# A change to a kernel

A Trainium2 kernel in raw Bass. Each change is traced through the code before it is run; then its result is given, and at the end why.

## The inputs

From the reference program:

~~~python
kernel_name = 'mk_sandwich_d1_jaxref_r4_cc52a4'
_drawn_inputs = setup_inputs
def setup_inputs(seed: int=0):
    np.random.seed(seed)
    _w = jnp.asarray
    def _L0_attn_setup():
        import jax, jax.numpy as jnp
        import numpy as np
        import math
        D_MODEL = 256
        NUM_HEADS = 16
        key = jax.random.key(seed)
        k1, k2, k3 = jax.random.split(key, 3)
        B, S = (2, 512)
        x = jax.random.normal(k1, (B, S, D_MODEL), dtype=jnp.float32)
        W_kqv = jax.random.normal(k2, (D_MODEL, 3 * D_MODEL), dtype=jnp.float32) * (1.0 / math.sqrt(D_MODEL))
        m = jax.random.normal(k3, (NUM_HEADS, 1, 1), dtype=jnp.float32)
        return {'x': x, 'W_kqv': W_kqv, 'm': m}
    _L0_attn_in = _L0_attn_setup()
    def _L0_ffn_setup():
        import jax, jax.numpy as jnp
        import numpy as np
        D_IN, D_HID = (256, 1024)
        def _ternary(key, shape):
            return jax.random.randint(key, shape, -1, 2).astype(jnp.float32)
        def _tlin(x, w, s):
            return jnp.einsum('bsi,oi->bso', x, w) * s
        key = jax.random.key(seed)
        ks = jax.random.split(key, 12)
        inv = lambda fan: 1.0 / np.sqrt(fan).astype(np.float32)
        return {'x': jax.random.normal(ks[0], (4, 512, D_IN), dtype=jnp.float32), 'w1_w': _ternary(ks[1], (D_HID, D_IN)), 'w1_s': jax.random.uniform(ks[2], (D_HID,), dtype=jnp.float32) * inv(D_IN), 'w2_w': _ternary(ks[3], (D_HID, D_IN)), 'w2_s': jax.random.uniform(ks[4], (D_HID,), dtype=jnp.float32) * inv(D_IN), 'h1_w': _ternary(ks[5], (D_HID, D_HID)), 'h1_s': jax.random.uniform(ks[6], (D_HID,), dtype=jnp.float32) * inv(D_HID), 'h2_w': _ternary(ks[7], (D_HID, D_HID)), 'h2_s': jax.random.uniform(ks[8], (D_HID,), dtype=jnp.float32) * inv(D_HID), 'w3_w': _ternary(ks[9], (D_IN, D_HID)), 'w3_s': jax.random.uniform(ks[10], (D_IN,), dtype=jnp.float32) * inv(D_HID)}
    _L0_ffn_in = _L0_ffn_setup()
    _d = {'L0_attn_x': _L0_attn_in['x'], 'L0_attn_W_kqv': _L0_attn_in['W_kqv'], 'L0_attn_m': _L0_attn_in['m'], 'L0_ffn_w1_w': _L0_ffn_in['w1_w'], 'L0_ffn_w1_s': _L0_ffn_in['w1_s'], 'L0_ffn_w2_w': _L0_ffn_in['w2_w'], 'L0_ffn_w2_s': _L0_ffn_in['w2_s'], 'L0_ffn_h1_w': _L0_ffn_in['h1_w'], 'L0_ffn_h1_s': _L0_ffn_in['h1_s'], 'L0_ffn_h2_w': _L0_ffn_in['h2_w'], 'L0_ffn_h2_s': _L0_ffn_in['h2_s'], 'L0_ffn_w3_w': _L0_ffn_in['w3_w'], 'L0_ffn_w3_s': _L0_ffn_in['w3_s']}
    _x0 = _d['L0_attn_x']
    _d['L0_attn_x'] = jax.random.normal(jax.random.fold_in(jax.random.key(seed), 1), (2, 2048, 256), dtype=_x0.dtype)
    del _x0
    return _d
def setup_inputs(seed=0):
    import zlib
    import numpy as np
    out = dict(_drawn_inputs(seed))
    spreads = {}
    factors = {}
    for name, (base, spread) in spreads.items():
        noise = np.random.default_rng([zlib.crc32(name.encode()), seed]).standard_normal(out[name].shape)
        drawn = base * np.exp(spread * noise) if base else spread * noise
        out[name] = jnp.asarray(drawn.astype(out[name].dtype))
    for name, factor in factors.items():
        out[name] = (out[name] * factor).astype(out[name].dtype)
    return out
~~~

## The kernel

This version passes the check below. Parts that the changes do not touch are left out, as marked.

~~~python
import concourse.bass as bass
from concourse import mybir
from contextlib import ExitStack
F32 = mybir.dt.float32
F32R = mybir.dt.float32r
BF16 = mybir.dt.bfloat16
ALU = mybir.AluOpType
ACT = mybir.ActivationFunctionType
AX = mybir.AxisListType
RMAX = bass.bass_isa.ReduceOp.max
B, S, D = 2, 2048, 256
H = 16
HD = D // H
HID = 1024
P = 128
TB = 512
NT = TB // P
BLOCKS = B * S // TB
QB = S // TB
ST = S // P
DC = D // P
HC = HID // P
GH = 4
HG = H // GH
GROUPS = B * HG
VW = 32
EPS = 1e-5
SCORE_SCALE = 1.0 / D ** 0.5
R_MIX = 3 * HD
R_CUT = R_MIX + 2 * QB
R_ALL = R_CUT + 2
HALF = 64
MASK = -1.0e30
LOADS = 4 * GH + 2
STORES = 2 * 2 * DC + HG
RAMPS = GH
def load_ramp(eng, env, u):
    for h in range(GH):
        row = HALF * (h % 2) + R_MIX
        eng.dma_start(env["ks"][u][h // 2][row:row + 2 * QB + 2, :].bitcast(F32), env["ramp_r"][:, :].bitcast(F32)).then_inc(env["ramp_set"][u], 16)
def load_heads(eng, env, n, u, heads):
    kst, qst, loaded = env["kst"], env["qst"], env["loaded"][u]
    for h in heads:
        k, q, base = env["ks"][u][h // 2], env["qs"][u][h // 2], HALF * (h % 2)
        eng.dma_start(k[base:base + HD, :].bitcast(F32), kst[n * GH + h, 0:HD, :]).then_inc(loaded, 16)
        eng.dma_start(k[base + HD:base + R_MIX, :].bitcast(F32), kst[n * GH + h, :, :]).then_inc(loaded, 16)
        eng.dma_start(q[base:base + HD, :].bitcast(F32), qst[n * GH + h, HD:2 * HD, :]).then_inc(loaded, 16)
        eng.dma_start(q[base + HD:base + R_CUT, :].bitcast(F32), qst[n * GH + h, :, :]).then_inc(loaded, 16)
def load_values(eng, env, n, u):
    for half in range(2):
        rows = slice(half * S // 2, (half + 1) * S // 2)
        eng.dma_start(env["vg"][u][:, half * ST // 2:(half + 1) * ST // 2, :],
                      env["vs"][n, rows, :].rearrange("(t p) c -> p t c", p=P)).then_inc(env["loaded"][u], 16)
STATS = 3
def layernorm_stats(nc, dve, x_of, st, mv, done, base):
    for t in range(NT):
        last = nc.vector.bn_stats(st[:, t, :], x_of(t))
    last.then_inc(done, 1)
    dve.wait_ge(done, base + 1)
    dve.sem_inc(done, 1)
    for t in range(NT):
        last = nc.vector.bn_aggr(mv[:, t, :], st[:, t, :])
    last.then_inc(done, 1)
def inverse_deviation(nc, pool, mv, tmp, rs, env, done, base):
    nc.gpsimd.tensor_tensor(tmp[:, :], mv[:, :, 1], env["eps"][:, :], ALU.add).then_inc(done, 1)
    pool.wait_ge(done, base + 1)
    nc.gpsimd.tensor_tensor(rs[:, :], tmp[:, :], env["neg_half"][:, :], ALU.pow).then_inc(done, 1)
def stage_projections(nc, env):
    consts, kst, qst, vs = env["consts"], env["kst"], env["qst"], env["vs"]
    x, w_kqv, m = env["x"], env["w_kqv"], env["m"]
    with ExitStack() as ctx:
        def sb(name, shape, dt=F32):
            return ctx.enter_context(nc.sbuf_tensor(f"qkv_{name}", shape, dt))
        def bank(name, shape=(P, TB)):
            return ctx.enter_context(nc.psum_tensor(f"qkv_{name}", list(shape), F32))
        def sem(name):
            return ctx.enter_context(nc.semaphore(f"qkv_{name}"))
# ... lines 78 to 129 left out
        def _(sp):
# ... lines 131 to 141 left out
            def store_blocks(b, ii, last=False):
                for u in range(2):
# ... lines 144 to 146 left out
                    for c in range(DC):
                        heads = slice(b * H + c * (P // HD), b * H + (c + 1) * (P // HD))
                        for stack, src in ((kst, (kqh, kql)), (qst, (kql, kqh))):
                            chunk = c if stack is kst else DC + c
                            for k, part in enumerate(src):
                                sp.dma_start(stack[heads, k * HD:(k + 1) * HD, cols],
                                             part[u][:, chunk, :].bitcast(F32)).then_inc(stored[u], 16)
                    sp.wait_ge(v_done, 2 * g + 4)
                    for hg in range(HG):
                        dst = vs[b * HG + hg, cols, :].rearrange("(t p) c -> p t c", p=P)
                        sp.dma_start(dst, vt[u][:, :, hg * GH:(hg + 1) * GH, :].rearrange("p t h c -> p t (h c)")).then_inc(stored[u], 16)
                    if not last:
                        sp.wait_ge(stored[u], 16 * STORES * (b * QB // 2 + ii + 1))
                        sp.sem_inc(out_free, 1)
# ... lines 161 to 176 left out
            def one(g, u, load):
                pool.wait_ge(stats, STATS * g + STATS)
                inverse_deviation(nc, pool, mv[u], tmp[u], rs[u], env, rstd, 2 * g)
                if load:
                    pool.wait_ge(xn_done, g + 1)
                    pool.dma_start(xs[u][:, :, :], x_blocks[g + 2]).then_inc(x_in[u], 16)
            with pool.Fori(0, BLOCKS // 2 - 1) as r:
                for u in range(2):
                    one(2 * r + u, u, True)
            for u in range(2):
                one(BLOCKS - 2 + u, u, False)
        @block.vector
        def _(dve):
            for u in range(2):
                last = nc.vector.memset(vt[u][:, :, :, :], 0.0)
            last.then_inc(v_ones, 1)
            dve.wait_ge(v_ones, 1)
            for u in range(2):
                last = nc.vector.memset(vt[u][:, :, :, HD:HD + 1], 1.0)
            last.then_inc(v_ones, 1)
            dve.sem_inc(xl_done, DC)
            dve.sem_inc(kql_done, 2 * DC)
            dve.wait_ge(w_in, 48)
            dve.wait_ge(w_hi_done, 1)
            nc.vector.tensor_tensor(w_lo[:, :, :], w_raw[:, :, :], w_hi[:, :, :].bitcast(F32), ALU.subtract).then_inc(w_lo_done, 1)
            nc.vector.tensor_copy(env["ident_b"][:, :], ident)
            nc.vector.tensor_copy(env["mask_kq"][:, :], consts[:, P:2 * P])
            nc.vector.tensor_copy(env["mask_qk"][:, :], consts[:, 2 * P:3 * P])
            dve.wait_ge(ramp_in, 16)
            nc.vector.tensor_copy(env["ramp_r"][:, :], ramp[:, :]).then_inc(ramp_done, 1)
            nc.vector.tensor_copy(m_hi[:, :], m_col[:, :]).then_inc(m_done, 1)
            dve.wait_ge(m_done, 1)
            nc.vector.tensor_tensor(m_lo[:, :], m_col[:, :], m_hi[:, :].bitcast(F32), ALU.subtract).then_inc(m_done, 1)
            dve.wait_ge(m_done, 2)
            nc.vector.tensor_scalar(m_a[:, :], sel[:, 0:QB], m_hi[:, :].bitcast(F32), None, ALU.mult).then_inc(m_done, 1)
            dve.wait_ge(m_done, 3)
            nc.vector.scalar_tensor_tensor(m_b[:, :], sel[:, QB:2 * QB], m_lo[:, :], m_a[:, :], ALU.mult, ALU.add).then_inc(m_done, 1)
            dve.wait_ge(m_done, 4)
            nc.vector.tensor_copy(m_wide[:, :, :], m_b[:, :].unsqueeze(2).broadcast_to([P, QB, TB])).then_inc(m_done, 1)
            def find_stats(g, u):
                dve.wait_ge(x_in[u], 8 * (g - u) + 16)
                layernorm_stats(nc, dve, lambda t: xs[u][:, t, :], st[u], mv[u], stats, STATS * g)
            def normalise(g, u):
                dve.wait_ge(rstd, 2 * g + 2)
                for t in range(NT):
                    last = nc.vector.tensor_scalar(xn[u][:, t, :], xs[u][:, t, :], mv[u][:, t, 0:1], rs[u][:, t:t + 1],
                                                   ALU.subtract, ALU.mult)
                last.then_inc(xn_done, 1)
            def x_lo(g, u):
                for c in range(DC):
                    dve.wait_ge(xh_done, DC * g + c + 1)
                    nc.vector.tensor_tensor(xl[u][:, c, :], ps_x[c][:, :], xh[u][:, c, :].bitcast(F32), ALU.subtract).then_inc(xl_done, 1)
            def kq_lo(g, u, c):
                dve.wait_ge(kqh_done, 2 * DC * g + c + 1)
                nc.vector.scalar_tensor_tensor(kql[u][:, c, :], ps_kq[c][:, :], 1.0 if c < DC else SCORE_SCALE,
                                               kqh[u][:, c, :].bitcast(F32), ALU.mult, ALU.subtract).then_inc(kql_done, 1)
            def body(g, u, more):
                if more:
                    find_stats(g + 1, 1 - u)
                dve.wait_ge(out_free, g + 1)
                kq_lo(g, u, 0)
                if more:
                    normalise(g + 1, 1 - u)
                for c in range(1, 2 * DC):
                    kq_lo(g, u, c)
                if more:
                    x_lo(g + 1, 1 - u)
            find_stats(0, 0)
            normalise(0, 0)
            x_lo(0, 0)
            with dve.Fori(0, BLOCKS // 2 - 1) as r:
                for u in range(2):
                    body(2 * r + u, u, True)
            body(BLOCKS - 2, 0, True)
            body(BLOCKS - 1, 1, False)
        @block.scalar
        def _(act):
            act.wait_ge(w_in, 48)
            nc.scalar.activation(w_hi[:, :, :], w_raw[:, :, :], ACT.Copy).then_inc(w_hi_done, 1)
            act.wait_ge(v_ones, 2)
            act.sem_inc(v_done, 2)
            def x_hi(g, u):
                for c in range(DC):
                    act.wait_ge(x_t, DC * g + c + 1)
                    nc.scalar.activation(xh[u][:, c, :], ps_x[c][:, :], ACT.Copy).then_inc(xh_done, 1)
            def body(g, u, more):
                act.wait_ge(out_free, g + 1)
                for c in range(2 * DC):
                    act.wait_ge(kq_ps, 2 * DC * g + c + 1)
                    nc.scalar.activation(kqh[u][:, c, :], ps_kq[c][:, :], ACT.Copy,
                                         scale=1.0 if c < DC else SCORE_SCALE).then_inc(kqh_done, 1)
                if more:
                    x_hi(g + 1, 1 - u)
                for v in range(2):
                    act.wait_ge(v_ps, 2 * g + v + 1)
                    nc.scalar.activation(vt[u][:, 2 * v:2 * v + 2, :, 0:HD],
                                         ps_v[v][:, :, :].rearrange("p t (h d) -> p t h d", d=HD), ACT.Copy).then_inc(v_done, 1)
            x_hi(0, 0)
            with act.Fori(0, BLOCKS // 2 - 1) as r:
                for u in range(2):
                    body(2 * r + u, u, True)
            body(BLOCKS - 2, 0, True)
            body(BLOCKS - 1, 1, False)
        @block.tensor
        def _(pe):
            def turn(g, u):
                pe.wait_ge(xn_done, g + 1)
                for c in range(DC):
                    pe.wait_ge(xl_done, DC * g + c + 1)
                    for t in range(NT):
                        last = nc.tensor.transpose(ps_x[c][:, t * P:(t + 1) * P], xn[u][:, t, c * P:(c + 1) * P], ident)
                    last.then_inc(x_t, 1)
            def body(g, u, more):
                pe.wait_ge(xl_done, DC * g + 2 * DC)
                for c in range(2 * DC):
                    pe.wait_ge(kql_done, 2 * DC * g + c + 1)
                    n = 0
                    for k in range(DC):
                        for w, xx in ((w_hi, xh), (w_hi, xl), (w_lo, xh)):
                            last = nc.tensor.matmul(ps_kq[c][:, :], w[:, k, c * P:(c + 1) * P], xx[u][:, k, :],
                                                    start=(n == 0), stop=(n == 3 * DC - 1))
                            n += 1
                    last.then_inc(kq_ps, 1)
                if more:
                    turn(g + 1, 1 - u)
                for v in range(2):
                    pe.wait_ge(v_done, 2 * g + v + 1)
                    for j in range(2):
                        n = 0
                        for k in range(DC):
                            for w, xx in ((w_hi, xh), (w_hi, xl), (w_lo, xh)):
                                last = nc.tensor.matmul(ps_v[v][:, j, :], xx[u][:, k, (2 * v + j) * P:(2 * v + j + 1) * P],
                                                        w[:, k, 2 * D:3 * D], start=(n == 0), stop=(n == 3 * DC - 1))
                                n += 1
                    last.then_inc(v_ps, 1)
            turn(0, 0)
            pe.wait_ge(w_lo_done, 1)
            with pe.Fori(0, BLOCKS // 2 - 1) as r:
                for u in range(2):
                    body(2 * r + u, u, True)
            body(BLOCKS - 2, 0, True)
            body(BLOCKS - 1, 1, False)
def last_stores_landed(eng, env):
    for u in range(2):
        eng.wait_ge(env["stored"][u], 16 * STORES * (BLOCKS // 2))
MAX_UNITS = [(t, p, c, e) for t in range(ST) for p in range(GH // 2) for c in range(t // NT + 1) for e in range(2)]
STEPS = [(i, j) for i in range(QB) for j in range(NT * (i + 1))]
PER_STEP = len(MAX_UNITS) // len(STEPS)
LEAD = 80
RING = 3
P_SLOTS = 4
CUTS = 2 * GH
def first_step(i):
    return NT * i * (i + 1) // 2
def max_events(first, last):
    ends = [sum(GH * NT * (i + 1) for i in range(b + 1)) for b in range(QB)]
    out = []
    for at in range(first, last, PER_STEP):
        events = []
        for k in range(at, at + PER_STEP):
            events.append(("max", MAX_UNITS[k]))
            if k + 1 in ends:
                events.append(("finish", ends.index(k + 1)))
        if at in ends:
            events.append(("cut", ends.index(at)))
        out.append(events)
    return out
def prologue_schedule():
    return [(what, arg, 0) for events in max_events(0, LEAD) for what, arg in events]
def group_schedule(more):
    own, ahead = max_events(LEAD, len(MAX_UNITS)), max_events(0, LEAD)
    out = []
    for s, (i, j) in enumerate(STEPS):
        out.append(("scores", s, 0))
        if s < len(own):
            out += [(what, arg, 0) for what, arg in own[s]]
        else:
            if s == len(own):
                out.append(("cut", QB - 1, 0))
            if more:
                out += [(what, arg, 1) for what, arg in ahead[s - len(own)]]
        if s:
            if s - 1 == first_step(STEPS[s - 1][0]) and s > 1:
                out.append(("turn", STEPS[s - 1][0] - 1, 0))
            out.append(("values", s - 1, 0))
    return out + [("values", len(STEPS) - 1, 0), ("turn", QB - 1, 0)]
def ring_events(schedule):
    return [x for x in schedule if x[0] in ("max", "cut", "turn")]
UNITS_PROLOGUE = len(ring_events(prologue_schedule()))
UNITS_GROUP = len(ring_events(group_schedule(True)))
RING_START = RING + (-UNITS_PROLOGUE) % RING
assert UNITS_GROUP % RING == 0 and LEAD + len(STEPS) * PER_STEP == len(MAX_UNITS) + LEAD
def q_of(n):
    return RING_START + UNITS_PROLOGUE + UNITS_GROUP * n
def stage_attention(nc, env):
    att, loaded, ramp_set = env["att"], env["loaded"], env["ramp_set"]
    with ExitStack() as ctx:
        def sb(name, shape, dt=F32):
            return ctx.enter_context(nc.sbuf_tensor(f"att_{name}", shape, dt))
        def bank(name, shape=(P, TB)):
            return ctx.enter_context(nc.psum_tensor(f"att_{name}", list(shape), F32))
        def sem(name):
            return ctx.enter_context(nc.semaphore(f"att_{name}"))
        ident = env["consts"][:, 0:P]
        part_max = sb("part_max", [P, GH, ST, QB])
        neg_max = [sb(f"neg_max{n}", [P, P // NT, NT]) for n in range(2)]
        cut_hi = [sb(f"cut_hi{n}", [GH * NT, P], F32R) for n in range(2)]
        cut_lo = [sb(f"cut_lo{n}", [GH * NT, P], F32R) for n in range(2)]
        inv = sb("inv", [P, NT * GH])
        for name, shape, dt in (("ks", [P, S], F32R), ("qs", [P, S], F32R)):
            env[name].append([sb(f"{name}1{p}", shape, dt) for p in range(2)])
        env["vg"].append(sb("vg1", [P, ST, GH * VW]))
        ks, qs, vg = env["ks"], env["qs"], env["vg"]
        o_t = sb("o_t", [P, TB])
        probs = [sb(f"probs{n}", [P, GH, TB]) for n in range(P_SLOTS)]
        ps_s = [bank(f"ps_s{p}", (P, 2, TB)) for p in range(2)]
        ring = [bank(f"ring{n}") for n in range(RING)]
        ps_o = bank("ps_o")
        cut_set = sem("cut_set")
        scores_ps = sem("scores_ps")
        exp_done = sem("exp_done")
        pv_done = sem("pv_done")
        o_copied = sem("o_copied")
        ring_ps = sem("ring_ps")
        ring_used = sem("ring_used")
        max_done = sem("max_done")
        cut_part = sem("cut_part")
        inv_done = sem("inv_done")
        block = ctx.enter_context(nc.Block())
        @block.sync
        def _(sp):
            last_stores_landed(sp, env)
            load_ramp(sp, env, 1)
            sp.dma_start(env["xs"][:, :, :], env["x"].rearrange("b (i t p) d -> (b i) p t d", p=P, t=NT)[0]).then_inc(env["x_in"], 16)
            for n in range(2):
                sp.dma_start(staged(env["raw"], n, DC), first_layer_piece(env, n)).then_inc(env["w_in"][n], 16)
            def cuts(schedule, q0, n, u):
                for k, (what, i, ahead) in enumerate(ring_events(schedule)):
                    if what != "cut":
                        continue
                    w = QB * (n + ahead) + i
                    sp.wait_ge(ring_used, q0 + k + 1)
                    if not (isinstance(w, int) and w == 0):
                        sp.wait_ge(cut_set, 16 * CUTS * w)
                    for h in range(GH):
                        p, base = h // 2, HALF * (h % 2)
                        for r, src in enumerate((cut_hi, cut_lo)):
                            row = base + R_CUT + r
                            sp.dma_start(qs[(u + ahead) % 2][p][row:row + 1, i * TB:(i + 1) * TB].bitcast(F32),
                                         src[i % 2][h * NT:(h + 1) * NT, :].bitcast(F32)).then_inc(cut_set, 16)
            cuts(prologue_schedule(), RING_START, 0, 0)
            with sp.Fori(0, GROUPS // 2 - 1) as r:
                for u in range(2):
                    cuts(group_schedule(True), q_of(2 * r + u), 2 * r + u, u)
            cuts(group_schedule(True), q_of(GROUPS - 2), GROUPS - 2, 0)
            cuts(group_schedule(False), q_of(GROUPS - 1), GROUPS - 1, 1)
        @block.gpsimd
        def _(pool):
            with pool.Fori(0, 2) as k:
                pool.wait_ge(env["stats"], STATS * k + STATS)
                inverse_deviation(nc, pool, env["mv"], env["tmp"], env["rs"], env, env["rstd"], 2 * k)
        @block.scalar
        def _(act):
            last_stores_landed(act, env)
            act.sem_inc(exp_done, 2)
            act.sem_inc(o_copied, 1)
            def group(n, u, more):
                for s, (i, j) in enumerate(STEPS):
                    if s == 1 and more:
                        act.wait_ge(pv_done, len(STEPS) * n + P_SLOTS)
                        load_heads(act, env, n + 1, 1 - u, range(GH))
                        load_values(act, env, n + 1, 1 - u)
                    skip = max(0, (j - NT * i) * P)
                    for p in range(2):
                        act.wait_ge(scores_ps, 2 * len(STEPS) * n + 2 * s + p + 1)
                        if p == 0:
                            act.wait_ge(pv_done, len(STEPS) * n + s + 1)
                        nc.scalar.activation(probs[s % P_SLOTS][:, 2 * p:2 * p + 2, skip:TB], ps_s[p][:, :, skip:TB],
                                             ACT.Exp).then_inc(exp_done, 1)
                    if s == first_step(i) and i > 0:
                        copy_out(n, i - 1)
                copy_out(n, QB - 1)
            def copy_out(n, i):
                last_step = first_step(i + 1) - 1
                act.wait_ge(pv_done, len(STEPS) * n + last_step + 1 + P_SLOTS)
                nc.scalar.activation(o_t[:, :], ps_o[:, :], ACT.Copy).then_inc(o_copied, 1)
            with act.Fori(0, GROUPS // 2 - 1) as r:
                for u in range(2):
                    group(2 * r + u, u, True)
            group(GROUPS - 2, 0, True)
            group(GROUPS - 1, 1, False)
        @block.vector
        def _(dve):
            dve.sem_inc(ring_used, RING_START)
            for n in range(2):
                nc.vector.memset(neg_max[n][:, GH:, :], 0.0)
            def run(schedule, q0, bank0, n, u):
                q = k = 0
                for what, arg, ahead in schedule:
                    if what in ("scores", "values"):
                        continue
                    q, bank = q0 + k, (bank0 + k) % RING
                    if what == "finish":
                        dve.wait_ge(ring_used, q)
                        nc.vector.tensor_reduce(neg_max[arg % 2][:, 0:GH, :], part_max[:, :, NT * arg:NT * (arg + 1), 0:arg + 1],
                                                op=ALU.max, axis=AX.X, negate=True).then_inc(max_done, 1)
                        continue
                    dve.wait_ge(ring_ps, q + 1)
                    if what == "max":
                        t, p, c, e = arg
                        w = P * (t % NT + 1) if c == t // NT else TB
                        nc.vector.reduce_max(part_max[:, 2 * p + e, t, c:c + 1], ring[bank][:, 0:w], axis=AX.X).then_inc(ring_used, 1)
                    elif what == "cut":
                        nc.vector.tensor_copy(cut_hi[arg % 2][:, :], ring[bank][0:GH * NT, 0:P]).then_inc(cut_part, 1)
                        dve.wait_ge(cut_part, QB * (n + ahead) + arg + 1)
                        nc.vector.tensor_tensor(cut_lo[arg % 2][:, :], ring[bank][0:GH * NT, 0:P], cut_hi[arg % 2][:, :].bitcast(F32),
                                                ALU.subtract).then_inc(ring_used, 1)
                    else:
                        o = ring[bank][:, :].rearrange("p (g c) -> p g c", c=VW)
                        dve.wait_ge(ring_used, q)
                        nc.vector.reciprocal(inv[:, :], o[:, :, HD]).then_inc(inv_done, 1)
                        dve.wait_ge(inv_done, QB * n + arg + 1)
                        dst = att[:, bass.ds(n // HG * ST + NT * arg, NT), bass.ds(n % HG * (GH * HD), GH * HD)].rearrange("p t (h d) -> p t h d", d=HD)
                        nc.vector.tensor_tensor(dst, o[:, :, 0:HD].rearrange("p (t h) d -> p t h d", h=GH),
                                                inv[:, :].rearrange("p (t h) -> p t h", h=GH).unsqueeze(3).broadcast_to([P, NT, GH, HD]),
                                                ALU.mult).then_inc(ring_used, 1)
                    k += 1
            run(prologue_schedule(), RING_START, RING_START % RING, 0, 0)
            with dve.Fori(0, GROUPS // 2 - 1) as r:
                for u in range(2):
                    run(group_schedule(True), q_of(2 * r + u), 0, 2 * r + u, u)
            run(group_schedule(True), q_of(GROUPS - 2), 0, GROUPS - 2, 0)
            dve.wait_ge(ring_used, q_of(GROUPS - 1))
            prepare(nc, dve, env, 0, first=True)
            run(group_schedule(False), q_of(GROUPS - 1), 0, GROUPS - 1, 1)
        @block.tensor
        def _(pe):
            pe.sem_inc(pv_done, P_SLOTS)
            def scores(n, u, s):
                i, j = STEPS[s]
                if j == 0:
                    pe.wait_ge(cut_set, 16 * CUTS * (QB * n + i + 1))
                skip = max(0, (j - NT * i) * P)
                for p in range(2):
                    pe.wait_ge(exp_done, 2 * len(STEPS) * n + 2 * s + p + 1)
                    for e in range(2):
                        rows = slice(HALF * e, HALF * e + R_ALL)
                        last = nc.tensor.matmul(ps_s[p][:, e, skip:TB], ks[u][p][rows, j * P:(j + 1) * P],
                                                qs[u][p][rows, i * TB + skip:(i + 1) * TB], start=True, stop=j < NT * i)
                    if j >= NT * i:
                        for e in range(2):
                            last = nc.tensor.matmul(ps_s[p][:, e, skip:skip + P], env["ident_b"][:, :], env["mask_kq"][:, :],
                                                    start=False, stop=True)
                    last.then_inc(scores_ps, 1)
            def values(n, u, s):
                i, j = STEPS[s]
                skip = max(0, (j - NT * i) * P)
                pe.wait_ge(exp_done, 2 * len(STEPS) * n + 2 * s + 2 + 2)
                if j == 0:
                    pe.wait_ge(o_copied, QB * n + i + 1)
                for h in range(GH):
                    last = nc.tensor.matmul(ps_o[VW * h:VW * (h + 1), skip:TB], vg[u][:, j, VW * h:VW * (h + 1)],
                                            probs[s % P_SLOTS][:, h, skip:TB], start=(j == 0), stop=(j == NT * (i + 1) - 1))
                last.then_inc(pv_done, 1)
            def run(schedule, q0, bank0, n, u):
                k = 0
                for what, arg, ahead in schedule:
                    if what == "scores":
                        scores(n, u, arg)
                    elif what == "values":
                        values(n, u, arg)
                    elif what != "finish":
                        pe.wait_ge(ring_used, q0 + k - RING + 1)
                        if what == "max":
                            if arg == MAX_UNITS[0] and ahead:
                                pe.wait_ge(ramp_set[1 - u], 16 * RAMPS)
                                pe.wait_ge(loaded[1 - u], load_count(n + 1, 1 - u))
                            last = max_unit(ring[(bank0 + k) % RING], arg, (u + ahead) % 2)
                        elif what == "cut":
                            pe.wait_ge(max_done, QB * (n + ahead) + arg + 1)
                            last = nc.tensor.transpose(ring[(bank0 + k) % RING][:, 0:P], neg_max[arg % 2][:, :, :].rearrange("p h t -> p (h t)"), ident)
                        else:
                            pe.wait_ge(o_copied, QB * n + arg + 2)
                            for t in range(NT):
                                last = nc.tensor.transpose(ring[(bank0 + k) % RING][:, t * P:(t + 1) * P], o_t[:, t * P:(t + 1) * P], ident)
                        last.then_inc(ring_ps, 1)
                        k += 1
            def max_unit(bank, arg, u):
                t, p, c, e = arg
                diagonal = c == t // NT
                w = P * (t % NT + 1) if diagonal else TB
                rows = slice(HALF * e, HALF * e + R_CUT)
                last = nc.tensor.matmul(bank[:, 0:w], qs[u][p][rows, t * P:(t + 1) * P],
                                        ks[u][p][rows, c * TB:c * TB + w], start=True, stop=not diagonal)
                if diagonal:
                    last = nc.tensor.matmul(bank[:, w - P:w], env["ident_b"][:, :], env["mask_qk"][:, :], start=False, stop=True)
                return last
            def load_count(n, u):
                return 8 * LOADS * (n - u) + 16 * LOADS
            pe.sem_inc(ring_ps, RING_START)
            pe.wait_ge(ramp_set[0], 16 * RAMPS)
            pe.wait_ge(loaded[0], 16 * LOADS)
            run(prologue_schedule(), RING_START, RING_START % RING, 0, 0)
            with pe.Fori(0, GROUPS // 2 - 1) as r:
                for u in range(2):
                    run(group_schedule(True), q_of(2 * r + u), 0, 2 * r + u, u)
            run(group_schedule(True), q_of(GROUPS - 2), 0, GROUPS - 2, 0)
            run(group_schedule(False), q_of(GROUPS - 1), 0, GROUPS - 1, 1)
W_PIECE = HID
def weight_piece(src, hi, lo, o, n):
    chunks = src.shape[0] // P
    assert chunks * n == W_PIECE
    return src.rearrange("(c p) n -> p c n", p=P)[:, :, o:o + n], hi[:, :, o:o + n], lo[:, :, o:o + n], chunks
def staged(stage, n, chunks):
    return stage[n % 2][:, :, :].rearrange("p t d -> p (t d)").rearrange("p (c n) -> p c n", c=chunks)
def load_pieces(sp, pieces, stage, w_in, w_lo_done, there=0):
    for n, (src, _, _, chunks) in enumerate(pieces):
        if n < there:
            continue
        if n >= 2:
            sp.wait_ge(w_lo_done, n - 1)
        sp.dma_start(staged(stage, n, chunks), src).then_inc(w_in[n % 2], 16)
def piece_hi(nc, act, pieces, stage, n, w_in, w_hi_done):
    _, hi, _, chunks = pieces[n]
    act.wait_ge(w_in[n % 2], 16 * (n // 2 + 1))
    nc.scalar.activation(hi, staged(stage, n, chunks), ACT.Copy).then_inc(w_hi_done, 1)
def piece_lo(nc, dve, pieces, stage, n, w_hi_done, w_lo_done, low_max):
    _, hi, lo, chunks = pieces[n]
    dve.wait_ge(w_hi_done, n + 1)
    nc.vector.tensor_tensor(lo, staged(stage, n, chunks), hi.bitcast(F32), ALU.subtract).then_inc(w_lo_done, 1)
    if n:
        piece_low_max(nc, dve, pieces, n - 1, w_lo_done, low_max)
def piece_low_max(nc, dve, pieces, n, w_lo_done, low_max):
    dve.wait_ge(w_lo_done, n + 1)
    return nc.vector.tensor_reduce(low_max[:, n:n + 1], pieces[n][2].bitcast(F32), op=ALU.max, axis=AX.XY, apply_absolute_value=True)
def largest_low_part(nc, dve, pieces, w_lo_done, low_max, done):
    n = len(pieces)
    piece_low_max(nc, dve, pieces, n - 1, w_lo_done, low_max).then_inc(done, 1)
    dve.wait_ge(done, 1)
    nc.vector.reduce_max(low_max[:, n:n + 1], low_max[:, 0:n], axis=AX.X).then_inc(done, 1)
def low_over_partitions(nc, pool, low_max, low_all, done, all_done):
    n = low_max.shape[1] - 1
    pool.wait_ge(done, 2)
    nc.gpsimd.partition_all_reduce(low_all[:, :], low_max[:, n:n + 1], P, RMAX).then_inc(all_done, 1)
def by_weights(pe, low_all, all_done, blocks):
    pe.wait_ge(all_done, 1)
    bits = pe.value_load(low_all[0:1, 0:1].bitcast(mybir.dt.int32), min_val=0, max_val=2 ** 31 - 1)
    with pe.If(bits == 0):
        blocks(True)
    with pe.Else():
        blocks(False)
def passes(w_hi, w_lo, x_hi, x_lo, exact):
    return ((w_hi, x_hi), (w_hi, x_lo)) if exact else ((w_hi, x_hi), (w_hi, x_lo), (w_lo, x_hi))
def dense_512(nc, out, w_hi, w_lo, x_hi, x_lo, chunks, o, exact, ready=None):
    pairs = passes(w_hi, w_lo, x_hi, x_lo, exact)
    n = 0
    for c in range(chunks):
        if ready:
            ready(c)
        for w, xx in pairs:
            last = nc.tensor.matmul(out, w[:, c, o * P:(o + 1) * P], xx[:, c, :], start=(n == 0), stop=(n == len(pairs) * chunks - 1))
            n += 1
    return last
def prepare(nc, dve, env, g, first=False):
# ... lines 641 to 649 left out
    dve.wait_ge(a_done, g + 1)
    if not first:
        dve.wait_ge(env["x1_out"], 16 * g)
    nc.vector.tensor_tensor(xo[:, :, :], xn[:, :, :], xs[:, :, :], ALU.add).then_inc(x1_done, 1)
# ... lines 654 to 659 left out
def first_layer_piece(env, n):
    src, wide = env[("w1", "w2")[n % 2]], W_PIECE // DC
    return src.rearrange("(c p) n -> p c n", p=P)[:, :, n // 2 * wide:(n // 2 + 1) * wide]
def stage_ffn_in(nc, env):
    x, att, x1, h2 = env["x"], env["att"], env["x1"], env["h2"]
    with ExitStack() as ctx:
        def sb(name, shape, dt=F32):
            return ctx.enter_context(nc.sbuf_tensor(f"fin_{name}", shape, dt))
        def bank(name, shape=(P, TB)):
            return ctx.enter_context(nc.psum_tensor(f"fin_{name}", list(shape), F32))
        def sem(name):
            return ctx.enter_context(nc.semaphore(f"fin_{name}"))
# ... lines 672 to 681 left out
        HALFC = HC // 2
# ... lines 683 to 694 left out
        WIDE = W_PIECE // DC
        pieces = []
        for o in range(0, HID, WIDE):
            pieces += [weight_piece(env["w1"], w1h, w1l, o, WIDE), weight_piece(env["w2"], w2h, w2l, o, WIDE)]
        LAYER1_PIECES = len(pieces)
        pieces += [weight_piece(env["h1"], h1h, h1l, o * P, P) for o in range(HC)]
        low_max = sb("low_max", [P, len(pieces) + 1])
        block = ctx.enter_context(nc.Block())
        x_blocks = x.rearrange("b (i t p) d -> (b i) p t d", p=P, t=NT)
        LAST = BLOCKS - 1
        @block.sync
        def _(sp):
# ... lines 707 to 711 left out
            def body(g, last):
                if not last:
                    sp.wait_ge(x1_done, g + 2)
                    sp.dma_start(x1[g + 1], xo[:, :, :]).then_inc(x1_out, 16)
                for k in range(2):
                    sp.wait_ge(gelu_done, HC * g + HALFC * (k + 1) + 2)
                    sp.dma_start(h2[g, :, HALFC * k:HALFC * (k + 1), :], ho[:, :, :]).then_inc(h2_out, 16)
                    sp.wait_ge(h2_out, 32 * g + 16 * (k + 1))
                    sp.sem_inc(h2_free, 1)
# ... lines 721 to 728 left out
        def _(pool):
            def deviations(first, last):
                with pool.Fori(first, last) as k:
                    pool.wait_ge(stats, STATS * k + STATS)
                    inverse_deviation(nc, pool, mv, tmp, rs, env, rstd, 2 * k)
            deviations(2, 4)
            low_over_partitions(nc, pool, low_max, low_all, low_done, low_all_done)
            deviations(4, 2 * BLOCKS)
        @block.scalar
        def _(act):
            act.wait_ge(s_in, 16)
            act.sem_inc(gelu_done, 2)
            def x_parts(g):
                for c in range(DC):
                    act.wait_ge(x_t, DC * g + c + 1)
                    nc.scalar.activation(xh[:, c, :], ps_x[c][:, :], ACT.Copy).then_inc(xh_done, 1)
            def hidden_hi(g, o):
                act.wait_ge(hf_done, HC * g + o + 3)
                nc.scalar.activation(hh[:, o, :], hf[o % 2][:, :], ACT.Copy).then_inc(hh_done, 1)
            def body(g, last, first=False):
# ... lines 749 to 756 left out
                for o in range(HC):
# ... lines 758 to 760 left out
                    nc.scalar.activation(ho[:, o % HALFC, :], ps_2[o % 2][:, :], ACT.Gelu, scale=scales[:, 2, o:o + 1]).then_inc(gelu_done, 1)
                    if o == HALFC - 1 and not last:
                        x_parts(g + 1)
            for n in range(LAYER1_PIECES):
# ... lines 765 to 774 left out
            def x_parts(g):
                for c in range(DC):
                    dve.wait_ge(xh_done, DC * g + c + 1)
                    nc.vector.tensor_tensor(xl[:, c, :], ps_x[c][:, :], xh[:, c, :].bitcast(F32), ALU.subtract).then_inc(xl_done, 1)
            def hidden_lo(g, o):
                dve.wait_ge(hh_done, HC * g + o + 1)
                nc.vector.tensor_tensor(hl[:, o, :], hf[o % 2][:, :], hh[:, o, :].bitcast(F32), ALU.subtract).then_inc(hl_done, 1)
            def layer1(g, first=False):
                for o in range(HC):
                    dve.wait_ge(gate_done, HC * g + o + 1)
                    dve.wait_ge(hl_done, HC * g + o + 1)
                    nc.vector.scalar_tensor_tensor(hf[o % 2][:, :], ps_1[o % 2][:, 1, :], scales[:, 1, o:o + 1], gate[o % 2][:, :],
                                                   ALU.mult, ALU.mult).then_inc(hf_done, 1)
                    if o:
                        hidden_lo(g, o - 1)
                    if first:
                        piece_lo(nc, dve, pieces, stage, LAYER1_PIECES + o, w_hi_done, w_lo_done, low_max)
                hidden_lo(g, HC - 1)
# ... lines 793 to 805 left out
        def _(pe):
            def turn(g):
                pe.wait_ge(xn_done, g + 1)
                for c in range(DC):
                    for t in range(NT):
                        last = nc.tensor.transpose(ps_x[c][:, t * P:(t + 1) * P], xn[:, t, c * P:(c + 1) * P], ident)
                    last.then_inc(x_t, 1)
            def body(g, last_block, exact):
# ... lines 814 to 820 left out
                for o in range(HC):
                    pe.wait_ge(w_lo_done, LAYER1_PIECES + o + 1)
                    pe.wait_ge(gelu_done, HC * g + o + 1)
                    dense_512(nc, ps_2[o % 2][:, :], h1h, h1l, hh, hl, HC, o, exact,
                              ready=(lambda c: pe.wait_ge(hl_done, HC * g + c + 3)) if o == 0 else None).then_inc(l2_ps, 1)
                    if o == HALFC - 1 and not last_block:
                        turn(g + 1)
            def blocks(exact):
                with pe.Fori(1, LAST) as g:
                    body(g, False, exact)
                body(LAST, True, exact)
# ... lines 832 to 834 left out
def stage_ffn_out(nc, env):
    x1, h2, out = env["x1"], env["h2"], env["out"]
    with ExitStack() as ctx:
        def sb(name, shape, dt=F32):
            return ctx.enter_context(nc.sbuf_tensor(f"fout_{name}", shape, dt))
        def bank(name, shape=(P, TB)):
            return ctx.enter_context(nc.psum_tensor(f"fout_{name}", list(shape), F32))
        def sem(name):
            return ctx.enter_context(nc.semaphore(f"fout_{name}"))
# ... lines 844 to 866 left out
        pieces += [weight_piece(env["w3"], w3h, w3l, o * P, P) for o in range(DC)]
        low_max = sb("low_max", [P, len(pieces) + 1])
        block = ctx.enter_context(nc.Block())
        LAST = BLOCKS - 1
        out_blocks = out.rearrange("b (i t p) d -> (b i) p t d", p=P, t=NT)
        @block.sync
        def _(sp):
# ... lines 874 to 879 left out
            def body(g, last):
                if not last:
                    sp.wait_ge(al_done, HC // 2 * g + HC // 2)
                    sp.dma_start(hin[:, :, :], h2[g + 1]).then_inc(h_in, 16)
                sp.wait_ge(o_done, g + 1)
                sp.dma_start(out_blocks[g], yo[:, :, :]).then_inc(out_done, 16)
                if not last:
                    sp.dma_start(xr[:, :, :], x1[g + 1]).then_inc(x_in, 16)
            with sp.Fori(0, LAST) as g:
# ... lines 889 to 892 left out
        def _(pool):
            low_over_partitions(nc, pool, low_max, low_all, low_done, low_all_done)
            with pool.Fori(0, BLOCKS) as k:
                pool.wait_ge(stats, STATS * k + STATS)
                inverse_deviation(nc, pool, mv, tmp, rs, env, rstd, 2 * k)
        @block.scalar
        def _(act):
            act.wait_ge(s_in, 32)
            act.sem_inc(gelu_done, 4)
            def split(g, first=False):
                if not first:
                    act.wait_ge(h_in, 16 * g)
                for c in range(0, HC, 2):
                    if first:
                        act.wait_ge(h_first[c // 2], 16)
                    nc.scalar.activation(ah[:, c:c + 2, :], hin[:, c:c + 2, :], ACT.Copy).then_inc(ah_done, 1)
            def body(g, last, first=False):
# ... lines 910 to 917 left out
                if first:
                    piece_hi(nc, act, pieces, stage, HC + 1, w_in, w_hi_done)
                if not last:
                    split(g + 1)
            split(0, first=True)
# ... lines 923 to 928 left out
        def _(dve):
# ... lines 930 to 932 left out
            def split(g):
                for c in range(0, HC, 2):
                    dve.wait_ge(ah_done, HC // 2 * g + c // 2 + 1)
                    nc.vector.tensor_tensor(al[:, c:c + 2, :], hin[:, c:c + 2, :], ah[:, c:c + 2, :].bitcast(F32), ALU.subtract).then_inc(al_done, 1)
            def body(g, last_block, first=False):
# ... lines 938 to 942 left out
                if first:
                    piece_lo(nc, dve, pieces, stage, HC + 1, w_hi_done, w_lo_done, low_max)
                if not last_block:
                    split(g + 1)
                if first:
# ... lines 948 to 953 left out
                dve.wait_ge(rstd, 2 * g + 2)
                if not first:
                    dve.wait_ge(out_done, 16 * g)
                for t in range(NT):
# ... lines 958 to 969 left out
        def _(pe):
            def body(g, exact):
                for o in range(HC):
                    pe.wait_ge(w_lo_done, o + 1)
                    pe.wait_ge(gelu_done, HC * g + o + 1)
                    dense_512(nc, ps_3[o % 4][:, :], h2h, h2l, ah, al, HC, o, exact,
                              ready=(lambda c: pe.wait_ge(al_done, HC // 2 * g + c // 2 + 1)) if o == 0 else None).then_inc(l3_ps, 1)
                pe.wait_ge(w_lo_done, len(pieces))
                pairs = passes(w3h, w3l, bh, bl, exact)
                for t in range(NT):
                    pe.wait_ge(y_done, NT * g + t + 1)
                    n = 0
                    for c in range(HC):
                        if t == 0:
                            pe.wait_ge(bl_done, HC * g + c + 3)
                        for w, a in pairs:
                            last = nc.tensor.matmul(ps_y[t][:, 0:D], a[:, c, t * P:(t + 1) * P], w[:, c, :],
                                                    start=(n == 0), stop=(n == len(pairs) * HC - 1))
                            n += 1
                    last.then_inc(y_ps, 1)
            def blocks(exact):
                with pe.Fori(1, BLOCKS) as g:
                    body(g, exact)
            body(0, False)
            by_weights(pe, low_all, low_all_done, blocks)
def build(nc, x, w_kqv, m, w1, w2, h1, h2w, w3, scales, s3, consts_in, ramp_in, out):
    env = dict(x=x, w_kqv=w_kqv, m=m, w1=w1, w2=w2, h1=h1, h2w=h2w, w3=w3, scales=scales, s3=s3, out=out,
               consts_in=consts_in, ramp_in=ramp_in)
    env["kst"] = nc.dram_tensor("kst", [B * H, 2 * HD, S], F32).ap()
    env["qst"] = nc.dram_tensor("qst", [B * H, 2 * HD + 2 * QB, S], F32).ap()
    env["vs"] = nc.dram_tensor("vs", [GROUPS, S, GH * VW], F32).ap()
    env["x1"] = nc.dram_tensor("x1", [BLOCKS, P, NT, D], F32).ap()
    env["h2"] = nc.dram_tensor("h2", [BLOCKS, P, HC, TB], F32).ap()
    with (
        nc.sbuf_tensor("consts", [P, 3 * P + 8], F32) as consts,
        nc.sbuf_tensor("ident_b", [P, P], BF16) as ident_b,
        nc.sbuf_tensor("mask_kq", [P, P], BF16) as mask_kq,
        nc.sbuf_tensor("mask_qk", [P, P], BF16) as mask_qk,
        nc.sbuf_tensor("neg_half", [P, NT], F32) as neg_half,
        nc.sbuf_tensor("eps", [P, NT], F32) as eps,
    ):
        env.update(consts=consts, ident_b=ident_b, mask_kq=mask_kq, mask_qk=mask_qk, neg_half=neg_half, eps=eps)
        with nc.sbuf_tensor("att", [P, BLOCKS * NT, D], F32) as att, ExitStack() as outer:
            env["att"] = att
            def sb(name, shape, dt=F32):
                return outer.enter_context(nc.sbuf_tensor(name, shape, dt))
# ... lines 1016 to 1019 left out
            for name in ("x_in", "stats", "rstd", "a_done", "x1_done", "xn_done", "x1_out"):
                env[name] = outer.enter_context(nc.semaphore(f"ln_{name}"))
            env["w_in"] = [outer.enter_context(nc.semaphore(f"raw_in{n}")) for n in range(2)]
            with ExitStack() as ctx:
                env["ramp_r"] = ctx.enter_context(nc.sbuf_tensor("ramp_r", [2 * QB + 2, S], F32R))
                for name in ("ks", "qs"):
                    env[name] = [[ctx.enter_context(nc.sbuf_tensor(f"{name}0{p}", [P, S], F32R)) for p in range(2)]]
                env["vg"] = [ctx.enter_context(nc.sbuf_tensor("vg0", [P, ST, GH * VW], F32))]
                for name in ("loaded", "ramp_set", "stored"):
                    env[name] = [ctx.enter_context(nc.semaphore(f"{name}{u}")) for u in range(2)]
# ... lines 1030 to 1033 left out
def kernel(**inputs):
# ... lines 1035 to 1043 left out
    consts[:, 3 * P:] = np.tile(np.eye(8), (P // 8, 1))
# ... lines 1045 to 1053 left out
    args = [nc.dram_tensor(k, v.shape, _mybir.dt.from_np(v.dtype), kind="ExternalInput").ap() for k, v in arrays.items()]
    args.append(nc.dram_tensor("out_0", (B, S, D), F32, kind="ExternalOutput").ap())
# ... lines 1056 to 1058 left out
~~~

## The check

Each version is built for the chip and then run in the instruction-level simulator with its race detector on. The run must end, and the outputs must be finite and agree with the reference within bounds. A version can fail by a data race, a semaphore race, a deadlock, NaN or inf, wrong values, a read of memory that it has not written, or a refusal by the build. The simulator fills memory that was never written with NaN and refuses most reads of bytes that still belong to an earlier tile. The race detector takes semaphore waits and drains, with what follows from them, as order. Queue order serves between TensorE's matmuls and transposes, except in the row-tile case below; on another engine it does not order a compute instruction's write after an earlier compute instruction's read, whatever the distance. It also counts as data races, when nothing orders them, two engines on one PSUM bank and 32-partition quadrant, reads included; two matmuls from different row tiles of one tiling mode into one bank and quadrant; and two Pool instructions in which different Q7 cores both read or both write the same 16 partitions, the cores being counted from each operand's start partition. A wait on an engine's compute instruction covers its earlier compute instructions. Most reads of SBUF or PSUM bytes last written under another tensor's name are refused, padding included.

## Change 1, to the kernel above

~~~diff
--- before.py
+++ after.py
@@ -322,7 +322,7 @@
 MAX_UNITS = [(t, p, c, e) for t in range(ST) for p in range(GH // 2) for c in range(t // NT + 1) for e in range(2)]
 STEPS = [(i, j) for i in range(QB) for j in range(NT * (i + 1))]
 PER_STEP = len(MAX_UNITS) // len(STEPS)
-LEAD = 80
+LEAD = 104
 RING = 3
 P_SLOTS = 4
 CUTS = 2 * GH
@@ -349,16 +349,17 @@
     for s, (i, j) in enumerate(STEPS):
         out.append(("scores", s, 0))
         if s < len(own):
-            out += [(what, arg, 0) for what, arg in own[s]]
+            events = [(what, arg, 0) for what, arg in own[s]]
         else:
-            if s == len(own):
-                out.append(("cut", QB - 1, 0))
+            events = [("cut", QB - 1, 0)] if s == len(own) else []
             if more:
-                out += [(what, arg, 1) for what, arg in ahead[s - len(own)]]
+                events += [(what, arg, 1) for what, arg in ahead[s - len(own)]]
+        out += events[:PER_STEP // 2]
         if s:
             if s - 1 == first_step(STEPS[s - 1][0]) and s > 1:
                 out.append(("turn", STEPS[s - 1][0] - 1, 0))
             out.append(("values", s - 1, 0))
+        out += events[PER_STEP // 2:]
     return out + [("values", len(STEPS) - 1, 0), ("turn", QB - 1, 0)]
 def ring_events(schedule):
     return [x for x in schedule if x[0] in ("max", "cut", "turn")]
~~~

### Trace

1. Hunks.
 - `LEAD = 80` becomes 104. This alters `prologue_schedule`, the own/ahead split, `UNITS_PROLOGUE`, `RING_START` and `q_of`. It moves accesses to `ring`, `part_max`, `neg_max`, `cut_hi`, `cut_lo`, `qs` and the counts on `ring_ps`, `ring_used`, `max_done`, `cut_part`, `cut_set`.
 - `group_schedule` emits `events[:PER_STEP // 2]` before turn/values and the rest after. No new buffer, shape or pool.

2. Counts. `MAX_UNITS` has 4·4·(1+2+3+4) = 160 entries, `STEPS` has 40, and `PER_STEP` = 4. `ends` = 16, 48, 96, 160. Before: own 20 steps, ahead 20, prologue 80 max + 2 cuts. After: own (160−104)/4 = 14, ahead 26, and 14+26 = 40. The prologue now holds 104 max + cuts 0, 1, 2 = 107. A full group is 160+4+4 = 168, divisible by 3, so the assert holds.

3. Do ring banks still line up? `RING_START` = 3 + (−107 mod 3) = 4; the prologue starts at bank 1, and `q_of(0)` = 4+107 = 111, which is 0 mod 3, matching `bank0` 0. The first PE wait is `ring_used` ≥ 4−3+1 = 2, met by `dve.sem_inc(ring_used, RING_START)`. Closed.

4. Does the split of events cause a cycle? At s=1, PE does scores(1), two max units, values(0), two max units. At s=5 the turn falls between the halves. DVE and SP walk the same list, so q numbers agree. The turn needs `o_copied`; Activation reaches `copy_out` after exp of the first step of the new i, and its `pv_done` count covers values already issued. Finish still precedes its cut, because slicing keeps the list order. At s=14 the events are cut 3 and four max units. No cycle.

5. Are the next group's operands there by the earlier ahead start, s=14? Activation issues the loads at s=1 after `pv_done` ≥ 40n+4, meaning all values of group n−1. PE waits `loaded[1 - u]` at the first ahead unit. Own max ends at s=13, on `qs[u]`. Closed by that wait.

6. Is `part_max` overwritten while a finish reads it? Ahead units now reach t=12 (units 96–103) at s=38 and 39, and own finish 3 read t=12..15 at s=13. PE waited `max_done` for cut 3 at s=14, and the later max writes wait on `ring_ps` from PE. Ordered. `neg_max[0]`: finish 2 waits `ring_used` ≥ q, which covers cut 0, whose `ring_ps` wait covers PE's transpose. Closed.

7. Is each cut ready for its scores? Scores i=2 start at s=12, and cut 2 is now ahead or in the prologue. Scores i=3 start at s=24, with cut 3 at s=14. The waits `16 * CUTS * (QB * n + i + 1)` are still reachable. SP's own wait of 128·w before cut w keeps increments of successive cuts apart, so no semaphore race appears.

8. Can DVE overwrite `cut_hi[arg % 2]` while SP's DMA of cut w−2 still reads it? DVE's only waits in the cut branch are `ring_ps` and, between its two writes, `cut_part`; neither comes from the DMA. The protection must come through PE: its `cut_set` wait in `scores` precedes the transpose whose `ring_ps` DVE awaits.
 - Old timing: cut 2 sat at own index (96−80)/4 = 4, s=4, after scores(0) had waited `cut_set` ≥ 128. That covers cut 0.
 - New cut 3, s=14: scores(4) waited for cut 1. Next cut 0, s=14+4=18: scores(12) waited for cut 2. Next cut 1, s=26: scores(24) waited for cut 3. All ordered.
 - New cut 2 in the prologue: cut 0 writes `cut_hi[0]` after 16 units, SP issues eight DMAs reading `cut_hi[0]` and `cut_lo[0]`, and after unit 99 DVE writes `cut_hi[0]` again. The prologue contains no scores, so PE has waited on `ramp_set`, `loaded`, `ring_used`, `max_done`, never on `cut_set`.

9. Does any other path order it? SP waits 128 on `cut_set` before cut 1, but after that wait signals nothing to DVE or PE here except `cut_set` itself. Max units read rows up to `R_CUT` only and wait on no cut. The Trainium skill's DMA page says the completion semaphore is the ordering available for landed data; here the overwriting side has no such wait. The gap of about 80 units is time, not order.

10. The same in the loop: next cut 2 lies at s=14+24=38, its cut 0 at s=18. PE's `cut_set` waits up to s=38 reach only 128·(4n+4), while cut 0 of n+1 needs 128·(4n+5), awaited only in the next group. The pair is unordered there too.

11. Weighing: ring, loads, maxima and finish remain ordered. The DVE write of cut 2 into `cut_hi[0]` and `cut_lo[0]` against the DMA reads of cut 0 is unordered on every schedule, first in the prologue. Data may well be right by timing, but the race detector should report a data race.

Verdict before the run: it fails with a data race (chance of passing: 4 in 100).

### Result

The version failed with a data race.

~~~text
RaceCondition: Single-core race (core 0)
WRITE(att_cut_hi0) without proper synchronization with prior op READ(att_cut_hi0) that updates att_cut_set to 16, but this WRITE only waited on att_cut_set >= 0. The prior op is SDMA packets on HWDGE queue of SP (qSPDynamicHW) engines 0,1,2,3 (#131 on engine 0).
Prior Instruction I-1041 :  SP DMACopy wait:S[att_ring_used]>=25 out=[dt.float32@qs00_set+114688:[[2048, 1], [128, 4], [1, 128]]] in=[dt.float32@att_cut_hi0_set:[[128, 4], [1, 1], [1, 128]]] queue=qSPDynamicHW mode=Copy oob_is_err=True cce_op=AluOpType.bypass single_packet=False ant_dge_precooked=False  update:S[att_cut_set]+=16
Current Instruction I-3035 : DVE TensorCopy wait:S[att_ring_ps]>=107 out=[dt.float32r@att_cut_hi0_set:[[128, 16], [1, 128]]] in=[dt.float32@att_ring1_set:[[512, 16], [1, 128]]]  update:S[att_cut_part]++1
~~~

## Trying a fix

Steps 8 to 10 found this. Prior I-1041 is cut 0's DMA out of `att_cut_hi0`, taking `att_cut_set` to 16; current I-3035 is cut 2's `tensor_copy`, waiting only `att_ring_ps` >= 107. DVE itself must wait for cut w-2's full count; `cut_lo` needs it too.

~~~diff
--- before.py
+++ after.py
@@ -489,4 +489,7 @@
                         nc.vector.reduce_max(part_max[:, 2 * p + e, t, c:c + 1], ring[bank][:, 0:w], axis=AX.X).then_inc(ring_used, 1)
                     elif what == "cut":
+                        w = QB * (n + ahead) + arg
+                        if not (isinstance(w, int) and w < 2):
+                            dve.wait_ge(cut_set, 16 * CUTS * (w - 1))
                         nc.vector.tensor_copy(cut_hi[arg % 2][:, :], ring[bank][0:GH * NT, 0:P]).then_inc(cut_part, 1)
                         dve.wait_ge(cut_part, QB * (n + ahead) + arg + 1)
~~~

Before cut w, DVE waits for 128·(w-1), the completion of cuts 0 to w-2, which protects both buffers. Cut w-1 is issued only after SP waited for the same count, so its increments bring no semaphore race. Cut w-2 needs only earlier DVE work, so no cycle arises. In the loop w is at least 3, so the count stays positive. The remaining risk is a fault of the earlier schedule that this race hid; loads, maxima and ring counts recount cleanly. Chance of passing: 91 in 100.

The patched version passed the check.

The run confirms that the wait clears the race detector and builds in the loop; the patched version was not run on a chip. It cures the fault and keeps the change whole, though DVE may pause for cut w-2's DMAs. "DVE itself must wait": a PE wait on `cut_set` before the cut's `transpose` would also do. "needs only earlier DVE work": cut w-2 also waits in SP for `16 * CUTS * w` of its own w.

## Why change 1 failed

A DMA's full completion count tells that it is finished, as the Trainium skill's DMA page has it, and a compute engine's overwrite of its source has to be ordered behind its completion, here by a wait that leads back to that count.

At `LEAD = 80` cut 2 came at s=4, after `scores(4)` had waited `cut_set` ≥ 256.

On a chip the overwrite is equally unordered and could spoil the cut rows, though about 80 units of work may hide it; not run.

The trace in hindsight. Step 8 decided it; steps 9 and 10 hold, on the missing other path and on the loop.

One number in step 8 is false: "cut 0 writes `cut_hi[0]` after 16 units". The cut is appended after the four units of `at` = 16, so 20 units precede it: SP's wait is 4+20+1 = 25, as printed. Its "after unit 99" agrees with DVE's wait, 4+102+1 = 107.

The failing run settles the prologue doubt only. The loop pair of step 10 (cut 0 at s=18, cut 2 at s=38) follows from the code, but the message does not name it. In the patched version both cuts keep those places, and DVE's wait orders that pair too.

To carry over. When a schedule change moves a compute engine's writes to a reused buffer earlier, recheck that each overwrite still follows a wait on completion of the DMA that read it, especially where that wait was reached only through another engine's later work.
